# A change to a kernel

A Trainium2 kernel in Tile. Each change is traced through the code before it is run; then its result is given, and at the end why.

## The kernel

This version passes the check below.

~~~python
from contextlib import ExitStack
import concourse.bass as bass
import concourse.tile as tile
from concourse import mybir
from concourse.masks import make_identity
from concourse._compat import with_exitstack
F32 = mybir.dt.float32
AF = mybir.ActivationFunctionType
ALU = mybir.AluOpType
AX = mybir.AxisListType
P = 128
B = 32
NB = P // B
EPS = 1e-5
NEG_BIG = 1e10
SLOPE = 0.2
TINY = 1e-37
G = 2
STEP = 22.4
DIRECT = 4
class Order:
    def __init__(self):
        self.todo = []
    def at(self, place, fn, *args):
        self.todo.append((place, len(self.todo), fn, args))
    def issue(self):
        for _, _, fn, args in sorted(self.todo, key=lambda t: t[:2]):
            fn(*args)
@with_exitstack
def gat_then_hypergraph_kernel(
    ctx: ExitStack,
    tc: tile.TileContext,
    x: bass.AP,
    adj: bass.AP,
    w0: bass.AP,
    b0: bass.AP,
    a_self: bass.AP,
    a_neigh: bass.AP,
    w1t: bass.AP,
    b1: bass.AP,
    gamma: bass.AP,
    beta: bass.AP,
    w2t: bass.AP,
    b2: bass.AP,
    out: bass.AP,
):
    nc = tc.nc
    N, C, F = x.shape
    H, _, U = w0.shape
    DH = w1t.shape[1]
    KF = F // P
    KH = DH // P
    HB = H // 2
    FB = HB * U
    QH = H // 4
    E = 2 * HB
    U1 = U + 1
    const = ctx.enter_context(tc.tile_pool(name="const", bufs=1))
    io = ctx.enter_context(tc.tile_pool(name="io", bufs=8))
    wk = ctx.enter_context(tc.tile_pool(name="wk", bufs=2))
    dr = ctx.enter_context(tc.tile_pool(name="dr", bufs=2, space=bass.MemoryType.DRAM))
    gp = ctx.enter_context(tc.tile_pool(name="gp", bufs=2))
    sm = ctx.enter_context(tc.tile_pool(name="sm", bufs=4))
    ps = ctx.enter_context(tc.tile_pool(name="ps", bufs=4, space=bass.MemoryType.PSUM))
    pa = ctx.enter_context(tc.tile_pool(name="pa", bufs=1, space=bass.MemoryType.PSUM))
    ctx.enter_context(tc.manual_schedule())
    def psum(name):
        return ps.tile([P, 512], F32, tag="ps", name=name)
    def psum4(name):
        return pa.tile([P, 4, 512], F32, tag="pa", name=name)
    ident = const.tile([P, P], F32, name="ident")
    make_identity(nc, ident)
    neghalf = const.tile([P, 1], F32, name="neghalf")
    nc.gpsimd.memset(neghalf, -0.5)
    S = [dict() for _ in range(N)]
    SP = [dict() for _ in range(N // G)]
    def load_x(n):
        S[n]["xt"] = io.tile([P, F], F32, tag="xt", name=f"xt_{n}")
        nc.sync.dma_start(S[n]["xt"], x[n])
    def load_adj(g):
        s = SP[g]
        s["at"] = gp.tile([P, G, P], F32, tag="at", name=f"at_{g}")
        nc.sync.dma_start(s["at"], adj[g * G : (g + 1) * G].rearrange("n c e -> c n e"))
        s["w"] = gp.tile([P, G, P], F32, tag="w", name=f"w_{g}")
        nc.sync.dma_start(s["w"], adj[g * G : (g + 1) * G, 0, :].partition_broadcast(P))
    load_x(0)
    ROWS = (a_self, a_neigh, b0, b1, b2)
    rows = const.tile([1, 4 * F + DH], F32, name="rows")
    gb = const.tile([2 * KH, P], F32, name="gb")
    at_row = 0
    row_of = []
    for v in ROWS:
        flat = v.rearrange("h u -> (h u)") if len(v.shape) == 2 else v
        width = flat.shape[0]
        nc.scalar.dma_start(rows[:, at_row : at_row + width], flat.unsqueeze(0))
        row_of.append(at_row)
        at_row += width
    load_adj(0)
    w0_sb = const.tile([P, KF, 2, FB + E], F32, name="w0_sb")
    w1_sb = const.tile([P, KF, DH], F32, name="w1_sb")
    w2_sb = const.tile([P, KH, F], F32, name="w2_sb")
    def load_w0(k):
        for b in range(2):
            nc.sync.dma_start(
                w0_sb[:, k, b, 0:FB].rearrange("p (h u) -> p h u", h=HB),
                w0[b * HB : (b + 1) * HB, k * P : (k + 1) * P, :].rearrange(
                    "h p u -> p h u"
                ),
            )
    def load_w1():
        nc.sync.dma_start(w1_sb, w1t.rearrange("(k p) h -> p k h", p=P))
    def load_w2():
        nc.sync.dma_start(gb[0:KH], gamma.rearrange("(k p) -> k p", p=P))
        nc.sync.dma_start(gb[KH : 2 * KH], beta.rearrange("(k p) -> k p", p=P))
        nc.sync.dma_start(w2_sb, w2t.rearrange("(k p) o -> p k o", p=P))
    ones = const.tile([1, P], F32, name="ones")
    nc.vector.memset(ones, 1.0)
    b0_bc = const.tile([P, F], F32, name="b0_bc")
    b1_bc = const.tile([P, DH], F32, name="b1_bc")
    b2_bc = const.tile([P, F], F32, name="b2_bc")
    bw_bc = const.tile([P, F], F32, name="bw_bc")
    gbT = const.tile([P, 2 * KH], F32, name="gbT")
    gmean = const.tile([P, KH], F32, name="gmean")
    a_bc = [psum(f"a_bc_{t}") for t in range(2)]
    an_bc = wk.tile([P, F], F32, tag="h1", name="an_bc")
    def spread(out, at):
        nc.tensor.matmul(out, ones, rows[:, at : at + F], start=True, stop=True)
    def score_rows():
        for t in range(2):
            spread(a_bc[t], row_of[t])
        nc.scalar.copy(an_bc, a_bc[1])
    def score_weights(k):
        for t in range(2):
            prod = wk.tile([P, 2, FB], F32, tag=("v", "zT")[t], name=f"prod_{t}_{k}")
            (nc.vector, nc.gpsimd)[t].tensor_tensor(
                prod,
                w0_sb[:, k, :, 0:FB],
                (a_bc[0], an_bc)[t].rearrange("p (b c) -> p b c", b=2),
                ALU.mult,
            )
            nc.vector.tensor_reduce(
                w0_sb[:, k, :, FB + t * HB : FB + (t + 1) * HB],
                prod.rearrange("p b (h u) -> p b h u", u=U),
                AX.X,
                ALU.add,
            )
    def bias_rows(i, out):
        for q in range(out.shape[1] // F):
            t = psum(f"bias_{i}_{q}")
            spread(t, row_of[i] + q * F)
            nc.scalar.copy(out[:, q * F : (q + 1) * F], t)
    def turn_gb():
        t = psum("gb_ps")
        nc.tensor.transpose(t[:, 0 : 2 * KH], gb, ident[0 : 2 * KH, 0 : 2 * KH])
        nc.vector.tensor_copy(gbT, t[:, 0 : 2 * KH])
        nc.vector.tensor_scalar(gmean, gbT[:, 0:KH], 1.0 / DH, None, ALU.mult)
    EW = P + QH
    pads = []
    for i in range(2):
        pad = const.tile([P, 2 * EW], F32, name=f"pad_{i}")
        nc.vector.memset(pad, 0.0)
        nc.vector.memset(
            pad[:, 0:P].rearrange("p (q y) -> p q y", y=32)[:, :, QH : 2 * QH], 1.0
        )
        nc.vector.memset(
            pad[:, P : 2 * P].rearrange("p (q y) -> p q y", y=32)[:, :, 0:QH], 1.0
        )
        pads.append(pad)
    dh = const.tile([P, QH], F32, name="dh")
    iq = ident.rearrange("p (q y) -> p q y", y=32)
    for j in range(QH):
        nc.vector.tensor_reduce(
            dh[:, j : j + 1], iq[:, :, j : 2 * QH : QH], AX.XY, ALU.add
        )
    diag = const.tile([P, QH, P], F32, name="diag")
    nc.vector.tensor_copy(diag, dh.unsqueeze(2).to_broadcast([P, QH, P]))
    NF = 3
    feats = []
    for i in range(NF):
        t = const.tile([P, H, U1], F32, name=f"feats_{i}")
        nc.gpsimd.memset(t[:, :, U : U + 1], 1.0)
        feats.append(t)
    sw = {}
    def second_rows(key):
        sw[key] = psum(f"{key}_ps")
        col = gbT[:, KH : 2 * KH] if key == "bw" else gmean
        for k in range(KH):
            nc.tensor.matmul(
                sw[key],
                col[:, k : k + 1].to_broadcast([P, P]),
                w2_sb[:, k],
                start=(k == 0),
                stop=(k == KH - 1),
            )
        if key == "bw":
            nc.scalar.copy(bw_bc, sw["bw"])
    def second_weights():
        for k in range(KH):
            nc.vector.scalar_tensor_tensor(
                w2_sb[:, k], w2_sb[:, k], gbT[:, k : k + 1], sw["cm"], ALU.mult, ALU.subtract
            )
    def norm_stats(n, key, pieces):
        st = sm.tile([P, len(pieces), 6], F32, tag="st", name=f"st_{key}{n}")
        for j, piece in enumerate(pieces):
            nc.vector.bn_stats(st[:, j, :], piece)
        S[n]["st" + key] = st
    def norm_rstd(n, key):
        mv = sm.tile([P, 2], F32, tag="mv", name=f"mv_{key}{n}")
        nc.vector.bn_aggr(mv, S[n].pop("st" + key))
        ve = sm.tile([P, 1], F32, tag="ve", name=f"ve_{key}{n}")
        nc.gpsimd.tensor_scalar(ve, mv[:, 1:2], EPS, None, ALU.add)
        rstd = sm.tile([P, 1], F32, tag="rstd" + key, name=f"rstd_{key}{n}")
        nc.gpsimd.tensor_tensor(rstd, ve, neghalf, ALU.pow)
        S[n]["mv" + key], S[n]["rstd" + key] = mv, rstd
    def norm_relu(n, key, out, xt):
        mv, rstd = S[n].pop("mv" + key), S[n].pop("rstd" + key)
        nmr = sm.tile([P, 1], F32, tag="nmr" + key, name=f"nmr_{key}{n}")
        nc.gpsimd.tensor_scalar(nmr, mv[:, 0:1], -1.0, rstd, ALU.mult, ALU.mult)
        nc.scalar.activation(out, xt, AF.Relu, bias=nmr, scale=rstd)
    def blocks(n, rows):
        if n < DIRECT:
            return rows.rearrange("p (k b y) -> p k b y", b=NB, y=B)
        return rows.rearrange("p (b k y) -> p k b y", b=NB, y=B)
    def send(n, key, rows, k):
        S[n][key + "r"] = rows
        if n < DIRECT:
            return
        d = dr.tile([P, NB, k * B], F32, tag=key + "d", name=f"{key}d_{n}")
        S[n][key + "d"] = d
        nc.sync.dma_start(d, rows.rearrange("p (b c) -> p b c", b=NB))
    def fetch(n, key, k):
        if n < DIRECT:
            return
        d = S[n].pop(key + "d")
        m = wk.tile(
            [P, NB, k * B], F32, tag=key + "m", name=f"{key}m_{n}", bufs=2
        )
        S[n][key + "m"] = m
        for b in range(NB):
            nc.sync.dma_start(
                m[b * B : (b + 1) * B], d[:, b, :].rearrange("(a x) r -> x a r", x=B)
            )
    def turn(n, key, k, tag, bufs=2):
        rows = S[n].pop(key + "r")
        S[n][tag] = wk.tile([P, k, P], F32, tag=tag, name=f"{tag}_{n}", bufs=bufs)
        if n < DIRECT:
            for q in range(k // 4):
                t = psum(f"{key}t_{n}_{q}")
                for j in range(4):
                    at = (q * 4 + j) * P
                    nc.tensor.transpose(t[:, j * P : (j + 1) * P], rows[:, at : at + P], ident)
                half = S[n][tag][:, q * 4 : (q + 1) * 4, :].rearrange("p k c -> p (k c)")
                if q:
                    nc.scalar.copy(half, t)
                else:
                    nc.vector.tensor_copy(half, t)
            return
        nc.vector.transpose(
            S[n][tag].rearrange("p k (a x) -> p k a x", x=B),
            S[n].pop(key + "m").rearrange("p a (k y) -> p k a y", y=B),
        )
    def adj_masks(g):
        s = SP[g]
        s["neg"] = gp.tile([P, G, P], F32, tag="neg", name=f"neg_{g}")
        nc.gpsimd.tensor_scalar(s["neg"], s["at"], 1.0, NEG_BIG, ALU.subtract, ALU.mult)
        s["hm"] = gp.tile([P, G, P], F32, tag="hm", name=f"hm_{g}")
        nc.vector.tensor_scalar(s["hm"], s["at"], 0.0, None, ALU.not_equal)
        hw = s.pop("w")
        nc.vector.tensor_tensor(hw, s["hm"], hw, ALU.mult)
        deg = sm.tile([P, G], F32, tag="deg", name=f"deg_{g}")
        nc.vector.tensor_reduce(deg, hw, AX.X, ALU.add)
        pos = sm.tile([P, G], F32, tag="pos", name=f"pos_{g}")
        nc.vector.tensor_scalar(pos, deg, 0.0, None, ALU.is_gt)
        nc.vector.tensor_scalar(deg, deg, TINY, None, ALU.max)
        nc.vector.reciprocal(deg, deg)
        s["dn"] = gp.tile([P, G], F32, tag="dn", name=f"dn_{g}", bufs=8)
        nc.vector.tensor_tensor(s["dn"], deg, pos, ALU.mult)
    def adj_turn(g):
        s = SP[g]
        s["a_ps"] = psum(f"a_{g}")
        hm = s.pop("hm")
        for i in range(G):
            nc.tensor.transpose(s["a_ps"][:, i * P : (i + 1) * P], hm[:, i, :], ident)
    def adj_weigh(g):
        s = SP[g]
        a_v = s.pop("a_ps")[:, : G * P].rearrange("p (g c) -> p g c", g=G)
        s["hmT"] = gp.tile([P, G, P], F32, tag="hmT", name=f"hmT_{g}")
        nc.scalar.copy(s["hmT"], a_v)
        be = sm.tile([P, G], F32, tag="be", name=f"be_{g}")
        nc.vector.tensor_reduce(be, s["hmT"], AX.X, ALU.add)
        nc.vector.tensor_scalar(be, be, 1.0, None, ALU.max)
        nc.vector.reciprocal(be, be)
        s["hmb"] = gp.tile([P, G, P], F32, tag="hmb", name=f"hmb_{g}")
        for i in range(G):
            nc.vector.tensor_scalar(
                s["hmb"][:, i, :], s["hmT"][:, i, :], be[:, i : i + 1], None, ALU.mult
            )
    def adj_square(g):
        s = SP[g]
        s["k_ps"] = psum(f"k_{g}")
        hmT, hmb = s.pop("hmT"), s.pop("hmb")
        for i in range(G):
            nc.tensor.matmul(
                s["k_ps"][:, i * P : (i + 1) * P],
                hmT[:, i, :],
                hmb[:, i, :],
                start=True,
                stop=True,
            )
    def adj_keep(g):
        s = SP[g]
        s["kk"] = gp.tile([P, G, P], F32, tag="kk", name=f"kk_{g}", bufs=6)
        nc.scalar.copy(
            s["kk"].rearrange("p g c -> p (g c)"), s.pop("k_ps")[:, : G * P]
        )
    def relu_x(n):
        s = S[n]
        s["xn"] = wk.tile([P, F], F32, tag="xn", name=f"xn_{n}")
        norm_relu(
            n,
            "a",
            blocks(n, s["xn"]),
            s["xt"].rearrange("p (k b y) -> p k b y", k=KF, y=B),
        )
    def features(n):
        s = S[n]
        s["f"] = psum4(f"f_{n}")
        hT = s.pop("hT")
        for k in range(KF):
            for b in range(2):
                nc.tensor.matmul(
                    s["f"][:, b, 0 : FB + E],
                    hT[:, k, :],
                    w0_sb[:, k, b, :],
                    start=(k == 0),
                    stop=(k == KF - 1),
                )
    def keep_features(n):
        s = S[n]
        f = s.pop("f")
        pad = pads[n % 2]
        for t in range(2):
            nc.vector.tensor_copy(
                pad[:, t * EW : t * EW + P]
                .rearrange("p (b q y) -> p b q y", b=2, y=32)[:, :, :, 0:QH],
                f[:, 0:2, FB + t * HB : FB + (t + 1) * HB].rearrange(
                    "p b (q j) -> p b q j", j=QH
                ),
            )
        nc.vector.tensor_tensor(
            feats[n % NF].rearrange("p (b h) u -> p b h u", b=2)[:, :, :, 0:U],
            f[:, 0:2, 0:FB].rearrange("p b (h u) -> p b h u", u=U),
            b0_bc.rearrange("p (b h u) -> p b h u", b=2, u=U),
            ALU.add,
        )
    def turn_e(n):
        s = S[n]
        s["eT"] = psum(f"eT_{n}")
        pad = pads[n % 2]
        for t in range(2):
            nc.tensor.transpose(
                s["eT"][:, t * P : (t + 1) * P], pad[:, t * P : (t + 1) * P], ident
            )
    def keep_e(n):
        s = S[n]
        eT = s.pop("eT")
        s["lt"] = wk.tile([P, P], F32, tag="lt", bufs=1, name=f"lt_{n}")
        nc.scalar.copy(s["lt"], eT[:, 0:P])
        s["rt"] = wk.tile([P, QH, P], F32, tag="rt", bufs=1, name=f"rt_{n}")
        nc.vector.tensor_tensor(
            s["rt"], diag, eT[:, P : 2 * P].unsqueeze(1).to_broadcast([P, QH, P]), ALU.mult
        )
    def scores(n):
        s = S[n]
        s["d"] = psum4(f"d_{n}")
        lt, rt = s.pop("lt"), s.pop("rt")
        for q in range(4):
            rows = slice(32 * q, 32 * q + 2 * QH)
            nc.tensor.matmul(
                s["d"][:, q, 0 : QH * P],
                lt[rows, :],
                rt[rows].rearrange("k h j -> k (h j)"),
                start=True,
                stop=True,
            )
    def leaky(n):
        s = S[n]
        d = s.pop("d")[:, :, 0 : QH * P]
        s["sc"] = wk.tile([P, H, P], F32, tag="sc", name=f"sc_{n}")
        part = s["sc"].rearrange("p (q h) j -> p q (h j)", q=4)
        nc.scalar.mul(part, d, SLOPE)
        s["dp"] = d, part
    def leaky_max(n):
        d, part = S[n].pop("dp")
        nc.vector.tensor_tensor(part, d, part, ALU.max)
    def mask(n):
        s = S[n]
        neg = SP[n // G]["neg"][:, n % G : n % G + 1, :]
        nc.gpsimd.tensor_tensor(s["sc"], s["sc"], neg.to_broadcast([P, H, P]), ALU.add)
    def row_max(n):
        s = S[n]
        s["nmx"] = sm.tile([P, H], F32, tag="nmx", name=f"nmx_{n}")
        nc.vector.tensor_reduce(s["nmx"], s["sc"], AX.X, ALU.max, negate=True)
    def exps(n):
        s = S[n]
        nmx, sc = s.pop("nmx"), s.pop("sc")
        s["pp"] = wk.tile([P, H * P], F32, tag="pp", name=f"pp_{n}")
        for h in range(H):
            nc.scalar.activation(
                blocks(n, s["pp"])[:, h],
                sc[:, h, :].rearrange("p (b y) -> p b y", y=B),
                AF.Exp,
                bias=nmx[:, h : h + 1],
            )
    def attend(n):
        s = S[n]
        s["av"] = psum4(f"av_{n}")
        pT = s.pop("pT")
        for h in range(H):
            b, j = divmod(h, HB)
            nc.tensor.matmul(
                s["av"][:, b, j * U1 : (j + 1) * U1],
                pT[:, h, :],
                feats[n % NF][:, h, :],
                start=True,
                stop=True,
            )
    def add_attention(n):
        s = S[n]
        av = s.pop("av")[:, 0:2, 0 : HB * U1].rearrange("p b (h u) -> p b h u", u=U1)
        rsum = sm.tile([P, 2, HB], F32, tag="rsum", name=f"rsum_{n}")
        nc.vector.reciprocal(rsum, av[:, :, :, U])
        o = wk.tile([P, 2, HB, U], F32, tag="o", name=f"o_{n}", bufs=1)
        for b in range(2):
            nc.vector.scalar_tensor_tensor(
                o[:, b],
                av[:, b, :, 0:U],
                0.0,
                rsum[:, b, :].unsqueeze(2).to_broadcast([P, HB, U]),
                ALU.max,
                ALU.mult,
            )
        nc.gpsimd.tensor_tensor(
            s["xt"], s["xt"], o.rearrange("p b h u -> p (b h u)"), ALU.add
        )
    def relu_h(n):
        s = S[n]
        s["h1"] = wk.tile([P, F], F32, tag="h1", name=f"h1_{n}")
        norm_relu(n, "b", s["h1"], s["xt"])
    def first_conv(n):
        s = S[n]
        s["z"] = psum(f"z_{n}")
        for k in range(KF):
            nc.tensor.matmul(
                s["z"][:, k * P : (k + 1) * P],
                s["h1"][:, k * P : (k + 1) * P],
                SP[n // G]["kk"][:, n % G, :],
                start=True,
                stop=True,
            )
    def keep_z(n):
        s = S[n]
        s["zT"] = wk.tile([P, KF, P], F32, tag="zT", name=f"zT_{n}")
        nc.scalar.copy(s["zT"].rearrange("p k c -> p (k c)"), s.pop("z"))
    def residual(n):
        s = S[n]
        nc.gpsimd.tensor_tensor(s["xt"], s["xt"], s["h1"], ALU.add)
        nc.gpsimd.tensor_tensor(s["xt"], s["xt"], b2_bc, ALU.add)
    def hidden(n, q, part):
        s = S[n]
        if part == 0:
            s[f"u{q}"] = psum(f"u_{n}_{q}")
        for k in range(part * KF // 2, (part + 1) * KF // 2):
            nc.tensor.matmul(
                s[f"u{q}"],
                s["zT"][:, k, :],
                w1_sb[:, k, q * 512 : (q + 1) * 512],
                start=(k == 0),
                stop=(k == KF - 1),
            )
    def keep_hidden(n, q):
        s = S[n]
        cols = slice(q * 512, (q + 1) * 512)
        if q == 0:
            s["r"] = wk.tile([P, DH], F32, tag="r", name=f"r_{n}")
        a = wk.tile([P, 512], F32, tag="a", name=f"a_{n}_{q}")
        nc.vector.scalar_tensor_tensor(
            a,
            s.pop(f"u{q}"),
            SP[n // G]["dn"][:, n % G : n % G + 1],
            b1_bc[:, cols],
            ALU.mult,
            ALU.add,
        )
        nc.scalar.activation(
            blocks(n, s["r"])[:, q * 4 : (q + 1) * 4],
            a.rearrange("p (k b y) -> p k b y", k=4, y=B),
            AF.Relu,
        )
    def outward(n, ks):
        s = S[n]
        if 0 in ks:
            s["vp"] = psum(f"v_{n}")
        for k in ks:
            nc.tensor.matmul(
                s["vp"],
                s["rT"][:, k, :],
                w2_sb[:, k, :],
                start=(k == 0),
                stop=(k == KH - 1),
            )
    def keep_v(n):
        s = S[n]
        s["v"] = wk.tile([P, F], F32, tag="v", name=f"v_{n}")
        s.pop("mvc")
        nc.vector.scalar_tensor_tensor(
            s["v"], s.pop("vp"), s.pop("rstdc"), bw_bc, ALU.mult, ALU.add
        )
    def second_conv(n):
        s = S[n]
        s["y"] = psum(f"y_{n}")
        nc.tensor.matmul(
            s["y"], SP[n // G]["kk"][:, n % G, :], s.pop("v"), start=True, stop=True
        )
    def finish(n):
        s = S[n]
        nc.vector.scalar_tensor_tensor(
            s["xt"],
            s.pop("y"),
            SP[n // G]["dn"][:, n % G : n % G + 1],
            s["xt"],
            ALU.mult,
            ALU.add,
        )
        nc.sync.dma_start(out[n], s.pop("xt"))
    order = Order()
    order.at(-30, score_rows)
    for k in range(KF):
        order.at(-40 + k, load_w0, k)
        order.at(-12 + k, score_weights, k)
    order.at(-12, bias_rows, 2, b0_bc)
    order.at(45, turn_gb)
    order.at(2, load_w1)
    order.at(9.5, bias_rows, 3, b1_bc)
    order.at(9.6, bias_rows, 4, b2_bc)
    order.at(24, load_w2)
    order.at(50.1, second_rows, "bw")
    order.at(58.1, second_rows, "cm")
    order.at(59, second_weights)
    for n in range(N):
        t = n * STEP
        if n % G == 0:
            g = n // G
            if g:
                order.at(t - 41, load_adj, g)
            order.at(t - 19.2, adj_masks, g)
            order.at(t - 10.8, adj_turn, g)
            order.at(t - 3.5, adj_weigh, g)
            order.at(t + 11.6, adj_square, g)
            order.at(t + 12.1, adj_keep, g)
        if n > 0:
            order.at(t - 34, load_x, n)
        order.at(t - 22, lambda n: norm_stats(n, "a", [S[n]["xt"]]), n)
        order.at(t - 21.5, norm_rstd, n, "a")
        order.at(t - 15.3, relu_x, n)
        order.at(t - 14.3, lambda n: send(n, "x", S[n].pop("xn"), KF), n)
        order.at(t - 11.3, lambda n: fetch(n, "x", KF), n)
        order.at(t - 4.6, lambda n: turn(n, "x", KF, "hT"), n)
        order.at(t, features, n)
        order.at(t + 3.6, keep_features, n)
        order.at(t + 6.2, turn_e, n)
        order.at(t + 6.5, keep_e, n)
        order.at(t + 8.2, scores, n)
        order.at(t + 8.9, leaky, n)
        order.at(t + 10.0, leaky_max, n)
        order.at(t + 11.3, mask, n)
        order.at(t + 13.7, row_max, n)
        order.at(t + 15.0, exps, n)
        order.at(t + 17.7, lambda n: send(n, "p", S[n].pop("pp"), H), n)
        order.at(t + 20.6, lambda n: fetch(n, "p", H), n)
        t += STEP
        order.at(t + 8.4, lambda n: turn(n, "p", H, "pT"), n)
        order.at(t + 15, attend, n)
        order.at(t + 16.7, add_attention, n)
        order.at(t + 19.4, lambda n: norm_stats(n, "b", [S[n]["xt"]]), n)
        order.at(t + 20.2, norm_rstd, n, "b")
        order.at(t + 21.3, relu_h, n)
        t += STEP
        order.at(t - 0.2, residual, n)
        order.at(t + 3.6, first_conv, n)
        order.at(t + 4.5, keep_z, n)
        order.at(t + 6.4, hidden, n, 0, 0)
        order.at(t + 8.8, hidden, n, 0, 1)
        order.at(t + 10.5, keep_hidden, n, 0)
        order.at(t + 12.0, hidden, n, 1, 0)
        order.at(t + 13.5, hidden, n, 1, 1)
        order.at(t + 15.2, keep_hidden, n, 1)
        order.at(t + 18.4, lambda n: send(n, "r", S[n]["r"], KH), n)
        order.at(
            t + 17.1,
            lambda n: norm_stats(
                n,
                "c",
                [S[n]["r"][:, q * 512 : (q + 1) * 512] for q in range(2)],
            ),
            n,
        )
        order.at(t + 18, norm_rstd, n, "c")
        order.at(t + 21.5, lambda n: fetch(n, "r", KH), n)
        t += STEP
        order.at(t + 12.6, lambda n: turn(n, "r", KH, "rT", 3), n)
        order.at(t + 17, outward, n, range(6))
        t += STEP
        order.at(t + 4.4, outward, n, range(6, KH))
        order.at(t + 7.2, keep_v, n)
        order.at(t + 11.0, second_conv, n)
        order.at(t + 12.0, finish, n)
    order.issue()
def kernel(**inputs):
    import numpy as np
    import concourse.bacc as bacc
    from concourse.bass_utils import run_bass_kernel_spmd
    nc = bacc.Bacc("TRN2", target_bir_lowering=False, num_devices=1)
    given = [
        ("x", inputs["x"]),
        ("adj", inputs["adj"]),
        ("w0", inputs["L0_gnn_W"]),
        ("b0", inputs["L0_gnn_b"]),
        ("a_self", inputs["L0_gnn_a_self"]),
        ("a_neigh", inputs["L0_gnn_a_neigh"]),
        ("w1t", np.asarray(inputs["L1_gnn_W1"]).T),
        ("b1", inputs["L1_gnn_b1"]),
        ("gamma", inputs["L1_gnn_gamma"]),
        ("beta", inputs["L1_gnn_beta"]),
        ("w2t", np.asarray(inputs["L1_gnn_W2"]).T),
        ("b2", inputs["L1_gnn_b2"]),
    ]
    arrays, args = {}, []
    for name, a in given:
        a = np.ascontiguousarray(a)
        arrays[f"in_{name}"] = a
        args.append(
            nc.dram_tensor(
                f"in_{name}", a.shape, mybir.dt.from_np(a.dtype), kind="ExternalInput"
            ).ap()
        )
    out = nc.dram_tensor("out_0", arrays["in_x"].shape, F32, kind="ExternalOutput").ap()
    with tile.TileContext(nc) as tc:
        gat_then_hypergraph_kernel(tc, *args, out)
    r = run_bass_kernel_spmd(nc, [arrays], core_ids=[0])
    return r.results[0]["out_0"]
~~~

## The check

Each version is built for the chip and then run in the instruction-level simulator with its race detector on. The run must end, and the outputs must be finite and agree with the reference within bounds. A version can fail by a data race, a semaphore race, a deadlock, NaN or inf, wrong values, a read of memory that it has not written, or a refusal by the build. The simulator fills memory that was never written with NaN and refuses most reads of bytes that still belong to an earlier tile. Tile gives a tile its slot at its first write; tiles of one tag take their slots in the order in which the code first writes them, while other ready work may be reordered; a deadlock over slots is found when the kernel is built. The race detector takes semaphore waits and drains, with what follows from them, as order. Queue order serves between TensorE's matmuls and transposes, except in the row-tile case below; on another engine it does not order a compute instruction's write after an earlier compute instruction's read, whatever the distance. It also counts as data races, when nothing orders them, two engines on one PSUM bank and 32-partition quadrant, reads included; two matmuls from different row tiles of one tiling mode into one bank and quadrant; and two Pool instructions in which different Q7 cores both read or both write the same 16 partitions, the cores being counted from each operand's start partition. A wait on an engine's compute instruction covers its earlier compute instructions. Most reads of SBUF or PSUM bytes last written under another tensor's name are refused, padding included.

## Change 1, to the kernel above

~~~diff
--- before.py
+++ after.py
@@ -16,7 +16,7 @@
 SLOPE = 0.2
 TINY = 1e-37
 G = 2
-STEP = 22.4
+STEP = 21.3
 DIRECT = 4
 class Order:
     def __init__(self):
@@ -53,15 +53,18 @@
     HB = H // 2
     FB = HB * U
     QH = H // 4
+    KP = KH // 2
+    FV = F // 2
     E = 2 * HB
     U1 = U + 1
     const = ctx.enter_context(tc.tile_pool(name="const", bufs=1))
-    io = ctx.enter_context(tc.tile_pool(name="io", bufs=8))
+    io = ctx.enter_context(tc.tile_pool(name="io", bufs=10))
     wk = ctx.enter_context(tc.tile_pool(name="wk", bufs=2))
     dr = ctx.enter_context(tc.tile_pool(name="dr", bufs=2, space=bass.MemoryType.DRAM))
     gp = ctx.enter_context(tc.tile_pool(name="gp", bufs=2))
     sm = ctx.enter_context(tc.tile_pool(name="sm", bufs=4))
-    ps = ctx.enter_context(tc.tile_pool(name="ps", bufs=4, space=bass.MemoryType.PSUM))
+    ps = ctx.enter_context(tc.tile_pool(name="ps", bufs=2, space=bass.MemoryType.PSUM))
+    pv = ctx.enter_context(tc.tile_pool(name="pv", bufs=1, space=bass.MemoryType.PSUM))
     pa = ctx.enter_context(tc.tile_pool(name="pa", bufs=1, space=bass.MemoryType.PSUM))
     ctx.enter_context(tc.manual_schedule())
     def psum(name):
@@ -84,17 +87,20 @@
         s["w"] = gp.tile([P, G, P], F32, tag="w", name=f"w_{g}")
         nc.sync.dma_start(s["w"], adj[g * G : (g + 1) * G, 0, :].partition_broadcast(P))
     load_x(0)
-    ROWS = (a_self, a_neigh, b0, b1, b2)
-    rows = const.tile([1, 4 * F + DH], F32, name="rows")
+    t1, t2, t4 = (const.tile([P, KP, FV], F32, name=f"w2_t{i}") for i in (1, 2, 4))
     gb = const.tile([2 * KH, P], F32, name="gb")
-    at_row = 0
-    row_of = []
-    for v in ROWS:
+    rows = {}
+    for key, v, tile_, at in (
+        ("a_self", a_self, t1, 0),
+        ("a_neigh", a_neigh, t1, F),
+        ("b0", b0, t2, 0),
+        ("b2", b2, t2, F),
+        ("b1", b1, t4, 0),
+    ):
         flat = v.rearrange("h u -> (h u)") if len(v.shape) == 2 else v
-        width = flat.shape[0]
-        nc.scalar.dma_start(rows[:, at_row : at_row + width], flat.unsqueeze(0))
-        row_of.append(at_row)
-        at_row += width
+        row = tile_[0:1].rearrange("o k c -> o (k c)")
+        rows[key] = row[:, at : at + flat.shape[0]]
+        nc.scalar.dma_start(rows[key], flat.unsqueeze(0))
     load_adj(0)
     w0_sb = const.tile([P, KF, 2, FB + E], F32, name="w0_sb")
     w1_sb = const.tile([P, KF, DH], F32, name="w1_sb")
@@ -121,17 +127,18 @@
     bw_bc = const.tile([P, F], F32, name="bw_bc")
     gbT = const.tile([P, 2 * KH], F32, name="gbT")
     gmean = const.tile([P, KH], F32, name="gmean")
-    a_bc = [psum(f"a_bc_{t}") for t in range(2)]
+    a_ps = psum4("a_bc")
+    a_bc = [a_ps[:, t] for t in range(2)]
     an_bc = wk.tile([P, F], F32, tag="h1", name="an_bc")
-    def spread(out, at):
-        nc.tensor.matmul(out, ones, rows[:, at : at + F], start=True, stop=True)
+    def spread(out, row):
+        nc.tensor.matmul(out, ones, row, start=True, stop=True)
     def score_rows():
-        for t in range(2):
-            spread(a_bc[t], row_of[t])
+        spread(a_bc[0], rows["a_self"])
+        spread(a_bc[1], rows["a_neigh"])
         nc.scalar.copy(an_bc, a_bc[1])
     def score_weights(k):
         for t in range(2):
-            prod = wk.tile([P, 2, FB], F32, tag=("v", "zT")[t], name=f"prod_{t}_{k}")
+            prod = wk.tile([P, 2, FB], F32, tag=("xn", "zT")[t], name=f"prod_{t}_{k}")
             (nc.vector, nc.gpsimd)[t].tensor_tensor(
                 prod,
                 w0_sb[:, k, :, 0:FB],
@@ -144,10 +151,10 @@
                 AX.X,
                 ALU.add,
             )
-    def bias_rows(i, out):
+    def bias_rows(key, out):
         for q in range(out.shape[1] // F):
-            t = psum(f"bias_{i}_{q}")
-            spread(t, row_of[i] + q * F)
+            t = psum(f"{key}_{q}")
+            spread(t, rows[key][:, q * F : (q + 1) * F])
             nc.scalar.copy(out[:, q * F : (q + 1) * F], t)
     def turn_gb():
         t = psum("gb_ps")
@@ -199,6 +206,16 @@
             nc.vector.scalar_tensor_tensor(
                 w2_sb[:, k], w2_sb[:, k], gbT[:, k : k + 1], sw["cm"], ALU.mult, ALU.subtract
             )
+    W2 = {
+        (i, j): w2_sb[:, i * KP : (i + 1) * KP, j * FV : (j + 1) * FV]
+        for i in range(2)
+        for j in range(2)
+    }
+    def block_weights():
+        nc.gpsimd.tensor_tensor(t1, W2[0, 1], W2[0, 0], ALU.subtract)
+        nc.gpsimd.tensor_tensor(t2, W2[1, 1], t1, ALU.subtract)
+        nc.gpsimd.tensor_tensor(W2[0, 1], W2[1, 1], W2[0, 1], ALU.subtract)
+        nc.gpsimd.tensor_tensor(t4, W2[1, 0], t2, ALU.subtract)
     def norm_stats(n, key, pieces):
         st = sm.tile([P, len(pieces), 6], F32, tag="st", name=f"st_{key}{n}")
         for j, piece in enumerate(pieces):
@@ -233,7 +250,7 @@
             return
         d = S[n].pop(key + "d")
         m = wk.tile(
-            [P, NB, k * B], F32, tag=key + "m", name=f"{key}m_{n}", bufs=2
+            [P, NB, k * B], F32, tag=key + "m", name=f"{key}m_{n}", bufs=1 + (key == "x")
         )
         S[n][key + "m"] = m
         for b in range(NB):
@@ -281,11 +298,13 @@
         hm = s.pop("hm")
         for i in range(G):
             nc.tensor.transpose(s["a_ps"][:, i * P : (i + 1) * P], hm[:, i, :], ident)
-    def adj_weigh(g):
+    def adj_hold(g):
         s = SP[g]
         a_v = s.pop("a_ps")[:, : G * P].rearrange("p (g c) -> p g c", g=G)
         s["hmT"] = gp.tile([P, G, P], F32, tag="hmT", name=f"hmT_{g}")
         nc.scalar.copy(s["hmT"], a_v)
+    def adj_weigh(g):
+        s = SP[g]
         be = sm.tile([P, G], F32, tag="be", name=f"be_{g}")
         nc.vector.tensor_reduce(be, s["hmT"], AX.X, ALU.add)
         nc.vector.tensor_scalar(be, be, 1.0, None, ALU.max)
@@ -404,7 +423,7 @@
     def exps(n):
         s = S[n]
         nmx, sc = s.pop("nmx"), s.pop("sc")
-        s["pp"] = wk.tile([P, H * P], F32, tag="pp", name=f"pp_{n}")
+        s["pp"] = wk.tile([P, H * P], F32, tag="pp", name=f"pp_{n}", bufs=1)
         for h in range(H):
             nc.scalar.activation(
                 blocks(n, s["pp"])[:, h],
@@ -497,25 +516,75 @@
             a.rearrange("p (k b y) -> p k b y", k=4, y=B),
             AF.Relu,
         )
-    def outward(n, ks):
-        s = S[n]
-        if 0 in ks:
-            s["vp"] = psum(f"v_{n}")
-        for k in ks:
+    def sums(g, i):
+        a, b, p = S[g * G], S[g * G + 1], SP[g]
+        p[f"s{i}"] = wk.tile([P, KP, P], F32, tag=f"s{i}", name=f"s{i}_{g}", bufs=1)
+        a0, a1 = a["rT"][:, 0:KP], a["rT"][:, KP:KH]
+        b0, b1 = b["rT"][:, 0:KP], b["rT"][:, KP:KH]
+        x, y, op = {
+            1: (b0, b1, ALU.add),
+            2: (p.get("s1"), a0, ALU.subtract),
+            3: (a0, b0, ALU.subtract),
+            4: (a1, p.get("s2"), ALU.subtract),
+        }[i]
+        nc.gpsimd.tensor_tensor(p[f"s{i}"], x, y, op)
+    def product(g, i):
+        a, b, p = S[g * G], S[g * G + 1], SP[g]
+        left, right, bank = {
+            1: (a["rT"][:, 0:KP], W2[0, 0], "x"),
+            2: (a["rT"][:, KP:KH], W2[1, 0], "x"),
+            3: (p.get("s4"), W2[1, 1], "z"),
+            4: (b["rT"][:, KP:KH], t4, "y"),
+            5: (p.get("s1"), t1, "z"),
+            6: (p.get("s2"), t2, "y"),
+            7: (p.get("s3"), W2[0, 1], "y"),
+        }[i]
+        first = i in (1, 5, 6)
+        if first:
+            tag = "vy" if bank == "y" else "vx"
+            p[bank] = pv.tile([P, 512], F32, tag=tag, name=f"v{bank}_{g}")
+        for k in range(KP):
             nc.tensor.matmul(
-                s["vp"],
-                s["rT"][:, k, :],
-                w2_sb[:, k, :],
-                start=(k == 0),
-                stop=(k == KH - 1),
-            )
-    def keep_v(n):
-        s = S[n]
-        s["v"] = wk.tile([P, F], F32, tag="v", name=f"v_{n}")
-        s.pop("mvc")
+                p[bank][:, 0:FV],
+                left[:, k, :],
+                right[:, k, :],
+                start=(first and k == 0),
+                stop=(k == KP - 1),
+                skip_group_check=not first,
+            )
+    def temp(g, key):
+        SP[g][key] = wk.tile([P, FV], F32, tag=key, name=f"{key}_{g}", bufs=1)
+        return SP[g][key]
+    def keep_p1(g):
+        p = SP[g]
+        for i in range(G):
+            n = g * G + i
+            S[n].pop("mvc")
+            one = temp(g, f"one{i}")
+            nc.scalar.activation(one, p["x"][:, 0:FV], AF.Copy, scale=S[n]["rstdc"])
+        for key, i, j in (("a1", 0, 1), ("b1", 1, 1), ("b0", 1, 0)):
+            nc.gpsimd.tensor_tensor(
+                temp(g, key), p[f"one{i}"], bw_bc[:, j * FV : (j + 1) * FV], ALU.add
+            )
+    def meet(g, i, bank, out, other):
         nc.vector.scalar_tensor_tensor(
-            s["v"], s.pop("vp"), s.pop("rstdc"), bw_bc, ALU.mult, ALU.add
-        )
+            out, SP[g][bank][:, 0:FV], S[g * G + i]["rstdc"], other, ALU.mult, ALU.add
+        )
+    def new_v(n):
+        S[n]["v"] = wk.tile([P, F], F32, tag="v", name=f"v_{n}")
+    def keep_p2(g):
+        new_v(g * G)
+        meet(g, 0, "x", S[g * G]["v"][:, 0:FV], bw_bc[:, 0:FV])
+    def keep_p6(g):
+        meet(g, 0, "y", temp(g, "u2"), SP[g]["a1"])
+    def keep_p7(g):
+        meet(g, 1, "y", temp(g, "u3"), SP[g]["b1"])
+        new_v(g * G + 1)
+        meet(g, 1, "z", S[g * G + 1]["v"][:, FV:F], SP[g]["u3"])
+    def keep_p3(g):
+        meet(g, 0, "z", S[g * G]["v"][:, FV:F], SP[g]["u2"])
+    def keep_p4(g):
+        meet(g, 1, "y", S[g * G + 1]["v"][:, 0:FV], SP[g]["b0"])
     def second_conv(n):
         s = S[n]
         s["y"] = psum(f"y_{n}")
@@ -533,71 +602,74 @@
             ALU.add,
         )
         nc.sync.dma_start(out[n], s.pop("xt"))
+    KEEP = {1: keep_p1, 2: keep_p2, 3: keep_p3, 4: keep_p4, 6: keep_p6, 7: keep_p7}
     order = Order()
     order.at(-30, score_rows)
     for k in range(KF):
         order.at(-40 + k, load_w0, k)
         order.at(-12 + k, score_weights, k)
-    order.at(-12, bias_rows, 2, b0_bc)
+    order.at(-12, bias_rows, "b0", b0_bc)
     order.at(45, turn_gb)
     order.at(2, load_w1)
-    order.at(9.5, bias_rows, 3, b1_bc)
-    order.at(9.6, bias_rows, 4, b2_bc)
+    order.at(9.5, bias_rows, "b1", b1_bc)
+    order.at(9.6, bias_rows, "b2", b2_bc)
     order.at(24, load_w2)
     order.at(50.1, second_rows, "bw")
     order.at(58.1, second_rows, "cm")
     order.at(59, second_weights)
+    order.at(60, block_weights)
     for n in range(N):
         t = n * STEP
         if n % G == 0:
             g = n // G
             if g:
-                order.at(t - 41, load_adj, g)
-            order.at(t - 19.2, adj_masks, g)
-            order.at(t - 10.8, adj_turn, g)
-            order.at(t - 3.5, adj_weigh, g)
-            order.at(t + 11.6, adj_square, g)
-            order.at(t + 12.1, adj_keep, g)
+                order.at(t - 38, load_adj, g)
+            order.at(t - STEP + 5.8, adj_masks, g)
+            order.at(t - STEP + 8.0, adj_turn, g)
+            order.at(t - STEP + 8.1, adj_hold, g)
+            order.at(t - 2.5, adj_weigh, g)
+            order.at(t + 8.0, adj_square, g)
+            order.at(t + 8.1, adj_keep, g)
         if n > 0:
-            order.at(t - 34, load_x, n)
-        order.at(t - 22, lambda n: norm_stats(n, "a", [S[n]["xt"]]), n)
-        order.at(t - 21.5, norm_rstd, n, "a")
-        order.at(t - 15.3, relu_x, n)
-        order.at(t - 14.3, lambda n: send(n, "x", S[n].pop("xn"), KF), n)
-        order.at(t - 11.3, lambda n: fetch(n, "x", KF), n)
-        order.at(t - 4.6, lambda n: turn(n, "x", KF, "hT"), n)
+            order.at(t - 32, load_x, n)
+        order.at(t - 20, lambda n: norm_stats(n, "a", [S[n]["xt"]]), n)
+        order.at(t - 19.5, norm_rstd, n, "a")
+        order.at(t - 16.5, relu_x, n)
+        order.at(t - 15.5, lambda n: send(n, "x", S[n].pop("xn"), KF), n)
+        order.at(t - 12.5, lambda n: fetch(n, "x", KF), n)
+        order.at(t - 5.0, lambda n: turn(n, "x", KF, "hT"), n)
         order.at(t, features, n)
         order.at(t + 3.6, keep_features, n)
-        order.at(t + 6.2, turn_e, n)
-        order.at(t + 6.5, keep_e, n)
-        order.at(t + 8.2, scores, n)
-        order.at(t + 8.9, leaky, n)
-        order.at(t + 10.0, leaky_max, n)
-        order.at(t + 11.3, mask, n)
-        order.at(t + 13.7, row_max, n)
-        order.at(t + 15.0, exps, n)
-        order.at(t + 17.7, lambda n: send(n, "p", S[n].pop("pp"), H), n)
-        order.at(t + 20.6, lambda n: fetch(n, "p", H), n)
+        order.at(t + 4.45, turn_e, n)
+        order.at(t + 5.4, keep_e, n)
+        order.at(t + 7.3, scores, n)
+        order.at(t + 8.0, leaky, n)
+        order.at(t + 9.2, leaky_max, n)
+        order.at(t + 10.5, mask, n)
+        order.at(t + 13.0, row_max, n)
+        order.at(t + 14.3, exps, n)
+        order.at(t + 17.0, lambda n: send(n, "p", S[n].pop("pp"), H), n)
+        order.at(t + 20.0, lambda n: fetch(n, "p", H), n)
         t += STEP
-        order.at(t + 8.4, lambda n: turn(n, "p", H, "pT"), n)
-        order.at(t + 15, attend, n)
-        order.at(t + 16.7, add_attention, n)
-        order.at(t + 19.4, lambda n: norm_stats(n, "b", [S[n]["xt"]]), n)
-        order.at(t + 20.2, norm_rstd, n, "b")
-        order.at(t + 21.3, relu_h, n)
+        order.at(t + (4.4 if n < DIRECT else 7.8), lambda n: turn(n, "p", H, "pT"), n)
+        order.at(t + 17.0, attend, n)
+        order.at(t + 18.8, add_attention, n)
         t += STEP
-        order.at(t - 0.2, residual, n)
-        order.at(t + 3.6, first_conv, n)
-        order.at(t + 4.5, keep_z, n)
-        order.at(t + 6.4, hidden, n, 0, 0)
-        order.at(t + 8.8, hidden, n, 0, 1)
-        order.at(t + 10.5, keep_hidden, n, 0)
-        order.at(t + 12.0, hidden, n, 1, 0)
+        order.at(t - 0.2, lambda n: norm_stats(n, "b", [S[n]["xt"]]), n)
+        order.at(t + 0.7, norm_rstd, n, "b")
+        order.at(t + 2.0, relu_h, n)
+        order.at(t + 2.3, residual, n)
+        order.at(t + 6.4, first_conv, n)
+        order.at(t + 7.3, keep_z, n)
+        order.at(t + 9.9, hidden, n, 0, 0)
+        order.at(t + 10.0, hidden, n, 0, 1)
+        order.at(t + 13.8, keep_hidden, n, 0)
+        order.at(t + 13.4, hidden, n, 1, 0)
         order.at(t + 13.5, hidden, n, 1, 1)
-        order.at(t + 15.2, keep_hidden, n, 1)
-        order.at(t + 18.4, lambda n: send(n, "r", S[n]["r"], KH), n)
+        order.at(t + 17.1, keep_hidden, n, 1)
+        order.at(t + 18.7, lambda n: send(n, "r", S[n]["r"], KH), n)
         order.at(
-            t + 17.1,
+            t + 19.9,
             lambda n: norm_stats(
                 n,
                 "c",
@@ -605,16 +677,33 @@
             ),
             n,
         )
-        order.at(t + 18, norm_rstd, n, "c")
-        order.at(t + 21.5, lambda n: fetch(n, "r", KH), n)
         t += STEP
-        order.at(t + 12.6, lambda n: turn(n, "r", KH, "rT", 3), n)
-        order.at(t + 17, outward, n, range(6))
-        t += STEP
-        order.at(t + 4.4, outward, n, range(6, KH))
-        order.at(t + 7.2, keep_v, n)
-        order.at(t + 11.0, second_conv, n)
-        order.at(t + 12.0, finish, n)
+        order.at(t + 1.5, norm_rstd, n, "c")
+        order.at(t + 0.6, lambda n: fetch(n, "r", KH), n)
+        order.at(
+            t + (8.2 if n < DIRECT else 11.4), lambda n: turn(n, "r", KH, "rT", 3), n
+        )
+        if n % G == G - 1:
+            g = n // G
+            t += STEP
+            for i, place in ((1, 4.8), (2, 4.9), (3, 7), (4, 7.1)):
+                order.at(t + place, sums, g, i)
+            for i, place, keep in (
+                (1, 4.7, 6.5),
+                (2, 18.7, 20.3),
+                (6, 20.4, STEP + 0.8),
+                (5, STEP + 4.7, None),
+                (7, STEP + 8.3, STEP + 10.5),
+                (3, STEP + 18.7, STEP + 20.3),
+                (4, STEP + 20.4, STEP * 2 + 0.8),
+            ):
+                order.at(t + place, product, g, i)
+                if keep:
+                    order.at(t + keep, KEEP[i], g)
+            for i in range(G):
+                m = t + (2 + i) * STEP
+                order.at(m + 3.58, second_conv, g * G + i)
+                order.at(m + 4.6, finish, g * G + i)
     order.issue()
 def kernel(**inputs):
     import numpy as np
~~~

### Trace

1. Hunks in order.
- `STEP` goes from 22.4 to 21.3.
- `KP`=4 and `FV`=256 are new. `io` goes from 8 to 10 bufs, `ps` from 4 to 2, and `pv` is a new PSUM pool.
- `rows` moves into partition 0 of `t1`, `t2`, `t4`.
- `a_bc` becomes two banks of a `pa` tile, and DVE products move from tag `v` to `xn`.
- `block_weights` is new on Pool.
- `pm`, `rm` and `pp` go to one buffer.
- `adj_hold` is split from `adj_weigh`.
- `outward` and `keep_v` become `sums`, `product` and the `keep_p*` functions.
- The order table gets new places.

2. Rows. F is 512 and DH is 1024, so a row of `t1` holds 4*256 = 1024 floats. `a_self` takes 0..511 and `a_neigh` 512..1023; `b0` and `b2` fill `t2`, and `b1` fills `t4`. Only partition 0 is written, and `spread` reads only that partition, through the same tile. `block_weights` at 60 overwrites all of `t1`, `t2`, `t4`, after the reads at -30, -12, 9.5 and 9.6. Tile orders those pairs. No unwritten byte is read.

3. PSUM space. `ps` has 2 banks, `vx` and `vy` one each, and `pa` four. That is exactly 8.

4. SBUF space, in bytes per partition, with H=8 and U=64 (H is not printed) and small tiles rounded to 32.
- const 74816: `w0_sb` 8448, `w1_sb` and `w2_sb` 32768, the `t` tiles 12288, biases 10240, `feats` 6240, and smaller tiles.
- `io` 10*2048 = 20480.
- `wk` 96768: `h1`, `xn`, `zT`, `hT`, `xm`, `pm`, `rm`, `pp`, `a`, `v` at 4096 each = 40960; `pT`, `sc`, `r` and the four `s` at 8192 each = 32768; `rT` 12288; `o`, `lt`, `rt` 3584; temps 7168.
- `gp` 18688 and `sm` 1792.

The sum is 212544. The Trainium skill's SBUF page leaves about 208 KiB = 212992 after the descriptor scratch. It fits by about 300 bytes under these shapes.

5. Algebra, with rows a and b of a pair. S1=b0+b1, S2=S1-a0, S3=a0-b0, S4=a1-S2. `t1`=W01-W00, `t2`=W11-t1, then W01 becomes W11-W01, and `t4`=W10-t2, the negated usual T4.
- `x`=P1. `one0` and `one1` scale it by each row's rstd, and bias halves give `a1`, `b1`, `b0`.
- `x`+P2, scaled by ra, plus bias gives C11.
- `y`=P6 gives `u2`=ra(P1+P6)+bias.
- `y`+P7 gives `u3`=rb(P1+P6+P7)+bias.
- `z`=P5 gives C22=rb*P5+u3, and `z`+P3 gives C12=ra(P5+P3)+u2.
- `y`+b1*t4 gives C21=rb(P6+P7-P4)+`b0`, where `b0` holds rb*P1+bias.

All four are right. `t1` is formed before W01 is overwritten, and no product needs the old W01.

6. Is accumulation kept after a read in the middle? Products 1, 5 and 6 start, the others use `start` False. Per the Trainium skill's PSUM page, bits persist until a `first_mm` matmul covers that bank and quadrant, and a synchronised partial read is allowed. `vx` and `vy` are separate banks, so neither start clears the other. `vx` goes x (4.7 to 20.3), then z (S+4.7 to S+20.3), then the next pair's x at 2S+4.7. `vy` is last read at 2S+0.8 and restarted at 2S+20.4. Closed.

7. Operands. `sums`, `block_weights` and the bias adds are Pool with SBUF only. `meet` is DVE with one PSUM tensor. `keep_p1` reads PSUM on ACT with a pointer scale. Pool inputs and outputs all start at partition 0, so each core keeps its own 16. Legal.

8. Lifetimes, S=21.3.
- `rT_3` at 6S+8.2 takes rT_0's slot, last read by product 2 at 5S+18.7. `rT_4` at 7S+11.4 follows product 4 on rT_1 at 6S+20.4.
- `rstdc` of n=0 is last read at 6S+20.3, and n=4 writes at 7S+1.5; four buffers suffice.
- `pp_1` at S+14.3 follows the turn at S+4.4. `pm` is refilled at 20.0 after its turn at 7.8, and `rm` at 0.6 after 11.4.
- `s1` is last used at S+4.7 and rewritten at 2S+4.8. `b0` is read at 2S+0.8 and rewritten at 2S+6.5.
- `xt_0` finishes at 7S+4.6, and xt_10 loads at 10S-32. `kk` needs at most five of its six.

9. Tag `xn` at the start: xn_0 at -16.5 is read by the turn at -5; the products run at -12..-9. A product may take the slot of the product before it, freed by its reduce. Should one wait for xn_0 instead, the transposes reading it depend on ACT's write and earlier ACT copies, not on the products. No cycle.

10. Does `ps` with two slots lock up? In steady state: y 3.58-4.6, eT 4.45-5.4, z 6.4-7.3, a or k 8.0-8.1, u0 9.9-13.8, u1 13.4-17.1. At most two live at once. Early on, xt_2 turns at 37.6 with room. The tight place is near 59: u1_0 lives 56.0 to 59.7, `cm` 58.1 to 59, and xt_3 is turned at 63.9-5 = 58.9. In code order its transposes need a third slot. Its DVE copy is written before `second_weights` at 59, which frees `cm`.

11. Following that place: on a DVE queue held strictly to code order, the copy waits for the transposes, those for `cm`, and that for `second_weights` behind the copy, a cycle. By the stated rule, only first writes within a tag keep code order, and other ready work may move. `second_weights` needs only `cm`, `gbT` and `w2_sb`, all ready, so it may be issued ahead, after which xt_3 takes the slot. What `tc.manual_schedule()` does to that freedom is not printed.

12. Weighing. Algebra, PSUM bits, lifetimes and space close. The riskiest new access is the first write of `xt_3`'s PSUM tile with `bufs=2`; under the stated reordering, `second_weights` closes it by freeing `cm`. If the schedule were rigid, a deadlock at the build would come first. The forecast is a pass, with that deadlock as the main alternative.

Verdict before the run: it passes the check (chance of passing: 62 in 100).

### Result

The version deadlocked.

~~~text
DeadlockException: Deadlock detected!
Tile xt_3_0_550 (needed by I-551, InstMatmult from kernel.py::268) is waiting for a slot of tag 'ps' of pool 'ps' (bufs=2); all of that tag's slots are held by cm_ps_540, u_0_1_522.
If the tiles on a line above must be live at the same time, raise bufs= for their tag or give some of them another tag.
  line 737, in kernel: with tile.TileContext(nc) as tc:
~~~

## Trying a fix

Steps 10 and 11 found it. The refused `xt_3_0` is the turn of x at 58.9; `cm_ps` (58.1 to 59) and `u_0_1` (56.0 to 59.7) hold both `ps` slots. The reordering that step 11 hoped for did not free `cm_ps`.

~~~diff
--- before.py
+++ after.py
@@ -617,5 +617,5 @@
     order.at(50.1, second_rows, "bw")
     order.at(58.1, second_rows, "cm")
-    order.at(59, second_weights)
+    order.at(58.2, second_weights)
     order.at(60, block_weights)
     for n in range(N):
~~~

At 58.2 `second_weights` still follows the matmuls into `cm` and now ends its use before the turn at 58.9, which then lives beside `u_0_1` alone. Counted in code order over all nodes, `ps` never holds more than two tiles, and `pv`, `pa` and the SBUF tags stay within their buffers. `block_weights` still comes after. What remains is races or values that the deadlock hid. Chance of passing: 84 in 100.

The patched version passed the check.

The run confirms that moving one place, 59 to 58.2, is enough for every part of the check; the patched version was not run on a chip. It cures the fault: the last reader of `cm` now precedes the third tile, and both `ps` slots suffice. No part of the change is given up, but `xt_3`'s copy now follows the eight DVE instructions of `second_weights`. The other printed places need no mending in `ps`.

## Why change 1 failed

The deciding rule: a PSUM tile takes its slot at its first write, and under `tc.manual_schedule()` each engine issues its instructions in the order written, so other ready work is not reordered. Under that fixed order, a slot that a tile has to wait for is therefore safe only if its release does not depend on work queued behind the waiting tile. Here both releasing readers are DVE instructions written after the `nc.vector.tensor_copy(half, t)` that needs the blocked transposes.

Before the change, `bufs=4` gave room, and the turn stood at 67.2-4.6 = 62.6, after `second_weights`.

On a chip. The build stops while the instructions are being ordered, so no program exists and nothing reaches a chip.

The trace in hindsight. Step 10 found the three tiles with the right times. Step 11 then built the actual cycle and dismissed it: "`second_weights` needs only `cm`, `gbT` and `w2_sb`, all ready, so it may be issued ahead". A permission was used as a guarantee.

The printed code pointed the other way: it enters `tc.manual_schedule()` and sorts the calls registered with `order.at` by an explicit place. A version that needs a later DVE instruction to overtake an earlier one to obtain a slot was at risk on its face. Step 12 repeated the dismissal.

Step 10's "At most two live at once" holds for the steady state; `cm` is a one-off tile on top of it. The alternative that step 12 named was this same deadlock, and the patched version does not have it.

To carry over. When a change cuts a PSUM tag's `bufs` under `tc.manual_schedule()`, list the tag's tiles live in code order at every one-off setup place as well as in steady state. If one more tile than there are slots is first written before a release, do not count on reordering to rescue it.
